# A change to a kernel

A Trainium2 kernel in Tile for eight cores. Each change is traced through the code before it is run; then its result is given, and at the end why.

## The reference

~~~python
import numpy as np
import jax
import jax.numpy as jnp
def _softmax(x, axis=-1):
    return jax.nn.softmax(x, axis=axis)
def _gelu(x):
    return jax.nn.gelu(x, approximate=True)
def _silu(x):
    return jax.nn.silu(x)
def _sigmoid(x):
    return jax.nn.sigmoid(x)
def _layernorm(x, axis=-1, eps=1e-05):
    m = jnp.mean(x, axis=axis, keepdims=True)
    v = jnp.var(x, axis=axis, keepdims=True)
    return (x - m) / jnp.sqrt(v + eps)
def _scatter_add(tgt, idx, src, axis=0):
    return tgt.at[idx].add(src)
def _segment_sum(src, seg, n):
    return jax.ops.segment_sum(src, seg, n)
kernel_name = 'mk_sandwich_d1_jaxref_r8_4c7486'
def setup_float32(seed: int=0):
    np.random.seed(seed)
    _w = jnp.asarray
    def _L0_attn_setup():
        import jax, jax.numpy as jnp
        import numpy as np
        Bsz, L, D, N = (2, 256, 128, 16)
        LN_EPS = 1e-05
        key = jax.random.key(0)
        ks = jax.random.split(key, 5)
        A_log = -jnp.broadcast_to(jnp.log(jnp.arange(1, N + 1, dtype=jnp.float32))[None, :], (D, N))
        return {'x': jax.random.normal(ks[0], (Bsz, L, D), jnp.float32), 'W_dt': jax.random.normal(ks[1], (D, D), jnp.float32) * 0.02, 'b_dt': jnp.zeros((D,), jnp.float32), 'W_B': jax.random.normal(ks[2], (N, D), jnp.float32) * 0.02, 'W_C': jax.random.normal(ks[3], (N, D), jnp.float32) * 0.02, 'D_param': jnp.ones((D,), jnp.float32), 'A_log': A_log, 'gamma': jnp.ones((D,), jnp.float32), 'beta': jnp.zeros((D,), jnp.float32)}
    _L0_attn_in = _L0_attn_setup()
    def _L0_ffn_setup():
        import jax, jax.numpy as jnp
        import numpy as np
        B, S, D, H, E = (2, 256, 128, 512, 8)
        TOP_K = 2
        key = jax.random.key(0)
        ks = jax.random.split(key, 5)
        scale = 0.02
        return {'x': jax.random.normal(ks[0], (B, S, D), dtype=jnp.float32), 'gate_w': jax.random.normal(ks[1], (D, E), dtype=jnp.float32) * scale, 'gate_b': jnp.zeros((E,), dtype=jnp.float32), 'w1': jax.random.normal(ks[2], (E, D, H), dtype=jnp.float32) * scale, 'b1': jnp.zeros((E, H), dtype=jnp.float32), 'w2': jax.random.normal(ks[3], (E, H, D), dtype=jnp.float32) * scale, 'b2': jnp.zeros((E, D), dtype=jnp.float32)}
    _L0_ffn_in = _L0_ffn_setup()
    _d = {'L0_attn_x': _L0_attn_in['x'], 'L0_attn_W_dt': _L0_attn_in['W_dt'], 'L0_attn_b_dt': _L0_attn_in['b_dt'], 'L0_attn_W_B': _L0_attn_in['W_B'], 'L0_attn_W_C': _L0_attn_in['W_C'], 'L0_attn_D_param': _L0_attn_in['D_param'], 'L0_attn_A_log': _L0_attn_in['A_log'], 'L0_attn_gamma': _L0_attn_in['gamma'], 'L0_attn_beta': _L0_attn_in['beta'], 'L0_ffn_gate_w': _L0_ffn_in['gate_w'], 'L0_ffn_gate_b': _L0_ffn_in['gate_b'], 'L0_ffn_w1': _L0_ffn_in['w1'], 'L0_ffn_b1': _L0_ffn_in['b1'], 'L0_ffn_w2': _L0_ffn_in['w2'], 'L0_ffn_b2': _L0_ffn_in['b2']}
    _x0 = _d['L0_attn_x']
    _d['L0_attn_x'] = jax.random.normal(jax.random.fold_in(jax.random.key(0), 1), (8, 512, 128), dtype=_x0.dtype)
    del _x0
    return _d
def reference_float32(L0_attn_x, L0_attn_W_dt, L0_attn_b_dt, L0_attn_W_B, L0_attn_W_C, L0_attn_D_param, L0_attn_A_log, L0_attn_gamma, L0_attn_beta, L0_ffn_gate_w, L0_ffn_gate_b, L0_ffn_w1, L0_ffn_b1, L0_ffn_w2, L0_ffn_b2):
    def _L0_attn_ref(x, W_dt, b_dt, W_B, W_C, D_param, A_log, gamma, beta):
        import jax, jax.numpy as jnp
        import numpy as np
        Bsz, L, D, N = (2, 256, 128, 16)
        LN_EPS = 1e-05
        residual = x
        mu = jnp.mean(x, axis=-1, keepdims=True)
        var = jnp.var(x, axis=-1, keepdims=True)
        xn = (x - mu) * jax.lax.rsqrt(var + LN_EPS) * gamma + beta
        dt = jax.nn.softplus(xn @ W_dt.T + b_dt)
        A = -jnp.exp(A_log)
        B_in = xn @ W_B.T
        C_in = xn @ W_C.T
        A_bar = jnp.exp(dt[..., None] * A)
        Bx = dt[..., None] * B_in[:, :, None, :] * xn[..., None]
        def step(h, inputs):
            a_t, bx_t, c_t = inputs
            h = a_t * h + bx_t
            y_t = jnp.einsum('bn,bdn->bd', c_t, h)
            return (h, y_t)
        h0 = jnp.zeros((x.shape[0], D, N), x.dtype)
        _, ys = jax.lax.scan(step, h0, (jnp.transpose(A_bar, (1, 0, 2, 3)), jnp.transpose(Bx, (1, 0, 2, 3)), jnp.transpose(C_in, (1, 0, 2))))
        y = jnp.transpose(ys, (1, 0, 2)) + D_param * residual
        return y
    def _L0_ffn_ref(x, gate_w, gate_b, w1, b1, w2, b2):
        import jax, jax.numpy as jnp
        import numpy as np
        B, S, D, H, E = (2, 256, 128, 512, 8)
        TOP_K = 2
        gate_logits = jnp.einsum('bsd,de->bse', x, gate_w) + gate_b
        gate_weights = jax.nn.softmax(gate_logits, axis=-1)
        topk_values, topk_indices = jax.lax.top_k(gate_weights, TOP_K)
        hidden = jax.nn.relu(jnp.einsum('bsd,edh->bseh', x, w1) + b1)
        expert_out = jnp.einsum('bseh,ehd->bsed', hidden, w2) + b2
        sel = jnp.take_along_axis(expert_out, topk_indices[..., None], axis=2)
        return jnp.sum(topk_values[..., None] * sel, axis=2)
    x = L0_attn_x
    x = x + _layernorm(_L0_attn_ref(_layernorm(x, axis=-1), L0_attn_W_dt, L0_attn_b_dt, L0_attn_W_B, L0_attn_W_C, L0_attn_D_param, L0_attn_A_log, L0_attn_gamma, L0_attn_beta), axis=-1)
    x = x + _layernorm(_L0_ffn_ref(_layernorm(x, axis=-1), L0_ffn_gate_w, L0_ffn_gate_b, L0_ffn_w1, L0_ffn_b1, L0_ffn_w2, L0_ffn_b2), axis=-1)
    return x
_drawn_inputs = setup_float32
def setup_float32(seed=0):
    import zlib
    import numpy as np
    out = dict(_drawn_inputs(seed))
    spreads = {'L0_attn_b_dt': (0.0, 0.1),
     'L0_attn_D_param': (1.0, 0.2),
     'L0_attn_gamma': (1.0, 0.2),
     'L0_attn_beta': (0.0, 0.1),
     'L0_ffn_gate_b': (0.0, 0.1),
     'L0_ffn_b1': (0.0, 0.1),
     'L0_ffn_b2': (0.0, 0.1)}
    factors = {}
    for name, (base, spread) in spreads.items():
        noise = np.random.default_rng([zlib.crc32(name.encode()), seed]).standard_normal(out[name].shape)
        drawn = base * np.exp(spread * noise) if base else spread * noise
        out[name] = jnp.asarray(drawn.astype(out[name].dtype))
    for name, factor in factors.items():
        out[name] = (out[name] * factor).astype(out[name].dtype)
    return out
def setup_inputs():
    return {k: jnp.asarray(v).astype(jnp.bfloat16) for k, v in setup_float32(0).items()}
def reference(**inputs):
    out = reference_float32(**{k: v.astype(jnp.float32) for k, v in inputs.items()})
    return jax.tree.map(lambda v: v.astype(jnp.bfloat16), out)
~~~

## The kernel

This version passes the check below.

~~~python
from concourse import mybir
import concourse.bass as bass
from concourse.masks import make_identity
from concourse.kernels.custom_comms.mesh import tile_mesh_allgather_device
A = mybir.AluOpType
F = mybir.ActivationFunctionType
f32 = mybir.dt.float32
bf = mybir.dt.bfloat16
hf = mybir.dt.float16
P = 128
L = 512
NS = 16
NE = 8
HT = 4
EPS = 1e-5
GROUPS = [list(range(8))]
CHUNKS = [(0, 128), (128, 128), (256, 128), (384, 128)]
POOL_C = ((2, 1), (2, 2), (3, 0), (3, 1), (3, 2))
AHEAD = 150
PE_B = (8, 0, 0, 0)
def input_shard_spec():
    return {"L0_attn_x": (("core_a", "core_b", "hbm"), None, None)}
def adv(gen, k=1):
    for _ in range(k):
        if next(gen, gen) is gen:
            return
def after(tc, later, earlier):
    pass
def run(gen):
    for _ in gen:
        pass
def chain(*gens):
    for g in gens:
        yield from g
def kernel(tc, ins, outs):
    with tc.sbuf_pool(name="const", bufs=1) as cp, tc.sbuf_pool(name="work", bufs=4) as wp, \
            tc.psum_pool(name="ps", bufs=1) as pp:
        body(tc, ins, outs, cp, wp, pp)
def body(tc, ins, outs, cp, wp, pp):
    nc = tc.nc
    ms = tc.manual_schedule()
    ms.__enter__()
    V, S, G, T = nc.vector, nc.scalar, nc.gpsimd, nc.tensor
    x = ins["L0_attn_x"]
    out = outs[0]
    NC = len(CHUNKS)
    scr = [nc.dram_tensor("bc_scratch0", [1, 2 * NS, P], hf), nc.dram_tensor("bc_scratch1", [NC - 1, 2 * NS, P], hf)]
    x_all = cp.tile([P, L // P, P], bf, name="x_all")
    xt = [x_all[:, t0 // P:(t0 + tl) // P, :] for t0, tl in CHUNKS]
    def load_x(j0, j1):
        nc.sync.dma_start(out=x_all[:, j0:j1, :], in_=x[0, j0 * P:j1 * P, :].rearrange("(j p) d -> p j d", p=P))
    S.preload_act_table_set("natural_log_exp_and_others")
    alog_b = cp.tile([P, NS], bf, name="alog_b")
    wdt = cp.tile([P, P], bf, name="wdt")
    stk = cp.tile([2 * NS + 2, P], bf, name="stk")
    bdt = cp.tile([P, P], bf, name="bdt")
    load_x(0, 1)
    nc.sync.dma_start(out=stk[2 * NS:2 * NS + 1, :], in_=ins["L0_attn_gamma"][:].unsqueeze(0))
    nc.sync.dma_start(out=stk[2 * NS + 1:2 * NS + 2, :], in_=ins["L0_attn_beta"][:].unsqueeze(0))
    nc.sync.dma_start(out=stk[0:NS, :], in_=ins["L0_attn_W_B"][:, :])
    nc.sync.dma_start(out=stk[NS:2 * NS, :], in_=ins["L0_attn_W_C"][:, :])
    nc.sync.dma_start(out=wdt[:], in_=ins["L0_attn_W_dt"][:, :])
    V.memset(bdt[:], 0.0)
    idf = cp.tile([P, P], f32, name="idf")
    make_identity(nc, idf[:])
    nc.gpsimd.dma_start(out=alog_b[:], in_=ins["L0_attn_A_log"][:, :])
    nc.gpsimd.dma_start(out=bdt[0:1, :], in_=ins["L0_attn_b_dt"][:].unsqueeze(0))
    load_x(1, L // P)
    w1r = cp.tile([P, NE, 512], bf, name="w1r")
    w1 = cp.tile([P, NE, 512], hf, name="w1")
    w2 = cp.tile([P, NE, HT, P], bf, name="w2")
    w1v = ins["L0_ffn_w1"].rearrange("e d h -> d e h")
    nc.sync.dma_start(out=w1r[:, 0:4, :], in_=w1v[:, 0:4, :])
    idb = cp.tile([P, P], bf, name="idb")
    idh = cp.tile([P, P], hf, name="idh")
    ones = cp.tile([P, 384], bf, name="ones")
    epsc = cp.tile([P, 2], f32, name="epsc")
    V.memset(ones[:], 1.0)
    mrow = cp.tile([P, P], bf, name="mrow")
    brow = cp.tile([P, NE, P], bf, name="brow")
    xn2_all = cp.tile([P, NC, P], f32, name="xn2_all")
    b2 = cp.tile([P, P], hf, name="b2")
    b2r = cp.tile([NE, P], bf, name="b2r")
    gT = cp.tile([P, NC, P], hf, name="gT")
    b1 = cp.tile([P, 512], bf, name="b1")
    V.memset(b1[:], 0.0)
    G.memset(b2[:], 0.0)
    V.memset(brow[:], 0.0)
    V.memset(epsc[:, 0:1], EPS)
    V.memset(epsc[:, 1:2], EPS * EPS)
    def warm(n):
        wt = pp.tile([P, 2, 256], f32, name="wt", tag="pa", bufs=2)
        for i in range(n):
            T.matmul(wt[:, i % 2, :], lhsT=ones[:, 0:P], rhs=ones[:, 0:256], start=True, stop=True)
    gw_b = cp.tile([P, NE], bf, name="gw_b")
    gwz = cp.tile([P, NE], bf, name="gwz")
    gb_b = cp.tile([1, NE], bf, name="gb_b")
    dbc = cp.tile([P, P], bf, name="dbc")
    nc.gpsimd.dma_start(out=dbc[:], in_=ins["L0_attn_D_param"][:].unsqueeze(0).to_broadcast([P, P]))
    nc.gpsimd.dma_start(out=gw_b[:], in_=ins["L0_ffn_gate_w"][:, :])
    nc.gpsimd.dma_start(out=gwz[:], in_=ins["L0_ffn_gate_w"][0:1, :].to_broadcast([P, NE]))
    nc.gpsimd.dma_start(out=gb_b[0:1, :], in_=ins["L0_ffn_gate_b"][:].unsqueeze(0))
    def rstd_of(var, shape, tag, bias=0, scale=1.0):
        l = wp.tile(shape, f32, name="ln" + tag, tag="ln" + tag)
        S.activation(l[:], var, F.Ln, bias=epsc[:, bias:bias + 1], scale=scale)
        r = wp.tile(shape, f32, name="rs" + tag, tag="rs" + tag)
        S.activation(r[:], l[:], F.Exp, scale=-0.5)
        return r
    st8 = [dict() for _ in CHUNKS]
    JT = L // P
    mv_all = cp.tile([P, JT, 2], f32, name="mv_all")
    r1_all = cp.tile([P, 2, JT], f32, name="r1_all")
    r0_all = cp.tile([P, 2, JT], f32, name="r0_all")
    l_all = cp.tile([P, 2, JT], f32, name="l_all")
    st_all = cp.tile([P, JT, 6], f32, name="st_all")
    for c, (t0, tl) in enumerate(CHUNKS):
        js = slice(t0 // P, (t0 + tl) // P)
        st8[c].update(J=tl // P, js=js, mv=mv_all[:, js, :], r1=r1_all[:, :, js], r0=r0_all[:, :, js], st=st_all[:, js, :])
    def stats(c):
        s = st8[c]
        for j in range(s["J"]):
            V.bn_stats(out=s["st"][:, j, :], in_=xt[c][:, j, :])
        for j in range(s["J"]):
            V.bn_aggr(out=s["mv"][:, j, :], in_=s["st"][:, j, :])
    def rstd1(js):
        S.activation(l_all[:, 0, js], mv_all[:, js, 1], F.Ln, bias=epsc[:, 1:2], scale=1.0 + EPS)
        S.activation(r1_all[:, 0, js], l_all[:, 0, js], F.Exp, scale=-0.5)
        V.scalar_tensor_tensor(r1_all[:, 1, js], mv_all[:, js, 0], -1.0, r1_all[:, 0, js], A.mult, A.mult)
    def rstd0_s(js):
        S.activation(l_all[:, 1, js], mv_all[:, js, 1], F.Ln, bias=epsc[:, 0:1])
        S.activation(r0_all[:, 0, js], l_all[:, 1, js], F.Exp, scale=-0.5)
    def rstd0_v(js):
        V.scalar_tensor_tensor(r0_all[:, 1, js], mv_all[:, js, 0], -1.0, r0_all[:, 0, js], A.mult, A.mult)
    a_all = cp.tile([P, NC, NS, P + 2], hf, name="a_all")
    bx_all = cp.tile([P, NC, NS, P + 2], hf, name="bx_all")
    h_all = cp.tile([P, NC, NS, P + 2], hf, name="h_all")
    G.memset(a_all[:].rearrange("p c n t -> p (c n) t")[:, :, 0:2], 0.0)
    G.memset(xn2_all[:, :, 0], 1.0)
    G.memset(gT[:], 0.0)
    G.memset(bx_all[:].rearrange("p c n t -> p (c n) t")[:, :, 0:2], 0.0)
    def norm_x(c0, c1):
        n = c1 - c0
        xh = cp.tile([P, n, P], hf, name=f"xh{c0}")
        ptx = pp.tile([P, n, P], hf, name="ptx", tag="hp", bufs=2)
        for i in range(n):
            V.tensor_scalar(xh[:, i, :], x_all[:, c0 + i, :], r1_all[:, 0, c0 + i:c0 + i + 1], r1_all[:, 1, c0 + i:c0 + i + 1], A.mult, A.add)
            T.transpose(ptx[:, i, :], xh[:, i, :], idh[:])
        return ptx
    def norm_t(c0, c1, ptx):
        xnT = cp.tile([P, (c1 - c0) * P], hf, name=f"xnT{c0}")
        S.activation(xnT[:].rearrange("d (j p) -> d j p", p=P), ptx[:], F.Identity, scale=gb[:, 0:1], bias=gb[:, 1:2])
        return xnT
    def proj(c0, c1, xnT):
        tl = (c1 - c0) * P
        pd = pp.tile([P, tl], f32, name="pd", tag="hp", bufs=2)
        pb_ = pp.tile([2 * NS, tl], f32, name="pbc", tag="misc")
        pdt, pbc = pd[:], pb_[:]
        T.matmul(pbc, lhsT=wbcT[:], rhs=xnT[:], start=True, stop=True)
        T.matmul(pdt, lhsT=wdtT[:], rhs=xnT[:], start=True, stop=False)
        st8[c0]["pm"] = T.matmul(pdt, lhsT=bdt[:], rhs=ones[:, 0:tl], start=False, stop=True)
        spa = cp.tile([P, tl], f32, name=f"spa{c0}")
        bcs = cp.tile([2 * NS, tl], hf, name=f"bcs{c0}")
        V.tensor_copy(bcs[:], pbc)
        nc.sync.dma_start(out=scr[min(c0, 1)][:, :, :].rearrange("j n t -> n j t"), in_=bcs[:].rearrange("n (j t) -> n j t", t=P))
        S.activation(spa[:], pdt, F.Abs)
        S.activation(spa[:], spa[:], F.Exp, scale=-1.0)
        st8[c0]["ln"] = S.activation(spa[:], spa[:], F.Ln, bias=1.0)
        yield
        dt = cp.tile([P, tl], hf, name=f"dt{c0}")
        V.scalar_tensor_tensor(dt[:], pdt, 0.0, spa[:], A.max, A.add)
        u = cp.tile([P, tl], hf, name=f"u{c0}")
        V.tensor_tensor(u[:], dt[:], xnT[:], A.mult)
        for c in range(c0, c1):
            sl = slice((c - c0) * P, (c - c0 + 1) * P)
            st8[c].update(dt=dt[:, sl], u=u[:, sl], xnT=xnT[:, sl], npe=PE_B[c], nper=4)
        yield
    def bcast(c):
        s = st8[c]
        npe = PE_B[c]
        s["bb"] = cp.tile([P, NS, P], hf, name=f"bb{c}")
        s["cb"] = cp.tile([P, NS, P], hf, name=f"cb{c}")
        src = scr[0][0] if c == 0 else scr[1][c - 1]
        def rd(dst, r0, r1):
            s["last_dma"] = nc.sync.dma_start(out=dst, in_=src[r0:r1, :].unsqueeze(0).to_broadcast([P, r1 - r0, P]))
        if npe < 8:
            rd(s["bb"][:, npe:8, :], npe, 8)
            yield
        rd(s["bb"][:, 8:16, :], 8, 16)
        yield
        for n in (0, 8):
            rd(s["cb"][:, n:n + 8, :], NS + n, NS + n + 8)
            yield
    def decay(c, g):
        s = st8[c]
        pa = pp.tile([P, 4, P], f32, name="pa", tag="pa", bufs=2)
        for i in range(4):
            T.matmul(pa[:, i, :], lhsT=dA[:, 4 * g + i, :], rhs=s["dt"], start=True, stop=True)
        S.activation(a_all[:, c, 4 * g:4 * g + 4, 2:], pa[:], F.Exp)
    def binput(c, g):
        s = st8[c]
        n = 4 * g
        sl = slice(n, n + 4)
        ub = s["u"].unsqueeze(1).to_broadcast([P, 4, P])
        if n < s["npe"]:
            V.tensor_tensor(bx_all[:, c, sl, 2:], s["pb"][g][:], ub, A.mult)
        else:
            s["last_bx"] = G.tensor_tensor(bx_all[:, c, sl, 2:], s["bb"][:, sl, :], ub, A.mult)
    def bpe(c, xnT):
        s = st8[c]
        s["pb"] = []
        for g in range(PE_B[c] // 4):
            pb = pp.tile([P, 4, P], f32, name="pb", tag="eo", bufs=2)
            for i in range(4):
                n = 4 * g + i
                T.matmul(pb[:, i, :], lhsT=wbcT[:, n:n + 1].to_broadcast([P, P]), rhs=xnT, start=True, stop=True)
            s["pb"].append(pb)
    def ydirect(c):
        s = st8[c]
        J, mv, r0 = s["J"], s["mv"], s["r0"]
        yD = cp.tile([P, J, P], f32, name=f"yD{c}")
        for j in range(J):
            d = G.tensor_scalar(yD[:, j, :], xt[c][:, j, :], r0[:, 0, j:j + 1], r0[:, 1, j:j + 1], A.mult, A.add)
            if c == NC - 1:
                after(tc, d, st8[0]["last_bx"])
        G.tensor_tensor(yD[:], yD[:], dbc[:].unsqueeze(1).to_broadcast([P, J, P]), A.mult)
        s.update(yD=yD)
    def scan_g(c, g):
        sl = slice(4 * g, 4 * g + 4)
        fl = lambda t: t[:, c, sl, :].rearrange("p n t -> p (n t)")
        V.tensor_tensor_scan(out=fl(h_all), data0=fl(a_all), data1=fl(bx_all), initial=0.0, op0=A.mult, op1=A.add)
    def carry(c, g):
        sl = slice(4 * g, 4 * g + 4)
        if c + 1 < NC:
            V.tensor_copy(bx_all[:, c + 1, sl, 1], h_all[:, c, sl, P + 1])
    yp_all = pp.tile([P, NC, P], f32, name="yp_all")
    def cmul(c, g):
        s = st8[c]
        sl = slice(g * 4, (g + 1) * 4)
        if g == 0:
            s["ch"] = wp.tile([P, NS, P], hf, name="ch")
        if True:
            eng = G if (c, g) in POOL_C else V
            m = eng.tensor_tensor(s["ch"][:, sl, :], h_all[:, c, sl, 2:], s["cb"][:, sl, :], A.mult)
            if eng is G:
                after(tc, m, st8[NC - 1]["last_bx"])
    def ysum(c, g):
        s = st8[c]
        yp = yp_all[:, c, :]
        if g == 0:
            T.matmul(yp, lhsT=idf[:], rhs=s["yD"][:, 0, :], start=True, stop=False, skip_group_check=True)
        for n in range(g * 4, (g + 1) * 4):
            T.matmul(yp, lhsT=s["ch"][:, n, :], rhs=idh[:], start=False, stop=(n == NS - 1), skip_group_check=True)
    def post(c):
        yield
        s = st8[c]
        t0, tl = CHUNKS[c]
        J = s["J"]
        yp = yp_all[:, c:c + 1, :]
        mvs = cp.tile([P, 3, J, 2], f32, name=f"mvs{c}")
        s6 = cp.tile([P, 3, J, 6], f32, name=f"s6{c}")
        x1 = wp.tile([P, J, P], f32, name="x1")
        if True:
            for j in range(J):
                V.bn_stats(out=s6[:, 0, j, :], in_=yp[:, j, :])
            for j in range(J):
                V.bn_aggr(out=mvs[:, 0, j, :], in_=s6[:, 0, j, :])
            ra = rstd_of(mvs[:, 0, :, 1], [P, J], "a")
        yield
        if True:
            for j in range(J):
                V.scalar_tensor_tensor(x1[:, j, :], yp[:, j, :], ra[:, j:j + 1], xt[c][:, j, :], A.mult, A.add)
            na = wp.tile([P, J], f32, name="na")
            for j in range(J):
                V.bn_stats(out=s6[:, 1, j, :], in_=x1[:, j, :])
            for j in range(J):
                V.bn_aggr(out=mvs[:, 1, j, :], in_=s6[:, 1, j, :])
            rb = rstd_of(mvs[:, 1, :, 1], [P, J], "b")
            V.tensor_tensor(na[:], mvs[:, 0, :, 0], ra[:], A.mult)
        yield
        if True:
            xn2 = xn2_all[:, c:c + 1, :]
            xT = wp.tile([P, J, P], hf, name="xT")
            xTf = wp.tile([P, J, P], f32, name="xTf")
            pxt, pl, pg = pm_all[:, c:c + 1, :], pm_all[:, c:c + 1, 0:NE], pm_all[0:NE, c, :]
            for j in range(J):
                V.tensor_scalar(xn2[:, j, 1:], x1[:, j, 1:], mvs[:, 1, j, 0:1], rb[:, j:j + 1], A.subtract, A.mult)
                T.transpose(pxt[:, j, :], xn2[:, j, :], idf[:])
            S.copy(xT[:], pxt)
            if c == NC - 1:
                V.tensor_copy(xTf[:], pxt)
            else:
                S.copy(xTf[:], pxt)
        yield
        mx = wp.tile([P, J, 8], f32, name="mx")
        nmx = wp.tile([P, J], f32, name="nmx")
        ex = wp.tile([P, J, NE], f32, name="ex")
        sm = wp.tile([P, 2, J], f32, name="sm")
        gt = wp.tile([P, J, NE], f32, name="gt")
        def router():
            for j in range(J):
                T.matmul(pl[:, j, :], lhsT=xTf[:, j, :], rhs=gw[:], start=True, stop=True, skip_group_check=True)
            yield
            for j in range(J):
                V.max(out=mx[:, j, :], in_=pl[:, j, :])
            V.tensor_scalar(nmx[:], mx[:, :, 0], -1.0, None, A.mult)
            for j in range(J):
                S.activation(ex[:, j, :], pl[:, j, :], F.Exp, bias=nmx[:, j:j + 1], accum_out=sm[:, 0, j:j + 1])
            yield
            V.reciprocal(out=sm[:, 1, :], in_=sm[:, 0, :])
            for j in range(J):
                V.scalar_tensor_tensor(gt[:, j, :], pl[:, j, :], mx[:, j, 1:2], ex[:, j, :], A.is_ge, A.mult)
            for j in range(J):
                V.tensor_scalar(gt[:, j, :], gt[:, j, :], sm[:, 1, j:j + 1], None, A.mult)
            T.transpose(pg, gt[:, 0, :], idf[:])
            S.copy(gT[0:NE, c, :], pg)
            yield
        xTv = xT[:].rearrange("p j t -> p (j t)")
        wide = c > 0
        ahead = 2 if wide else 1
        def hidden(e):
            hs = wp.tile([P, HT, tl], hf, name="hs", bufs=4)
            hp = pp.tile([P, HT, tl], f32, name="hp", tag="pa" if wide and e % 2 else "hp", bufs=2)
            for k in range(HT):
                T.matmul(hp[:, k, :], lhsT=w1[:, e, k::HT], rhs=xTv, start=True, stop=True)
            if c == NC - 1 and e == 3:
                V.tensor_scalar(hs[:], hp[:], 0.0, None, A.max)
            else:
                S.activation(hs[:], hp[:], F.Relu)
            return hs
        eos = {}
        egs = [wp.tile([P, NE, P], hf, name=f"eg{j}", tag=f"eg{j}") for j in range(J)]
        def second(e, hs):
            half = e // 4
            for j in range(J):
                if e % 4 == 0:
                    eos[half, j] = pp.tile([P, 4, P], f32, name="eo", bufs=2)
                for k in range(HT):
                    T.matmul(eos[half, j][:, e % 4, :], lhsT=hs[:, k, j * P:(j + 1) * P], rhs=w2[:, e, k, :], start=(k == 0), stop=(k == HT - 1), skip_group_check=True)
        def gate(e0, e1):
            hsl = slice(e0, e1)
            for j in range(J):
                V.tensor_tensor(egs[j][:, hsl, :], eos[e0 // 4, j][:, e0 % 4:e0 % 4 + e1 - e0, :], gt[:, j, hsl].unsqueeze(2).to_broadcast([P, e1 - e0, P]), A.mult)
        rt = router()
        def route():
            if c >= NC - 2:
                if True:
                    adv(rt)
            else:
                adv(rt)
        hss = {}
        for e in range(NE + ahead):
            if e < NE:
                hss[e] = hidden(e)
            if e == (0 if c >= NC - 2 else 1):
                route()
            if e >= ahead:
                second(e - ahead, hss.pop(e - ahead))
            yield
            if e in (2, 3):
                route()
            if e == (3 if c == NC - 1 else 4) + ahead and e < NE + ahead:
                gate(0, 4)
            if e == 5 + ahead and c == NC - 1:
                gate(4, 6)
        gate(6 if c == NC - 1 else 4, 8)
        yield
        z = pp.tile([P, J, P], f32, name="z", tag="pa", bufs=2)
        for j in range(J):
            for e in range(NE):
                if e == 4:
                    T.matmul(z[:, j, :], lhsT=gT[:, c, :], rhs=b2[:], start=False, stop=False, skip_group_check=True)
                T.matmul(z[:, j, :], lhsT=idh[:], rhs=egs[j][:, e, :], start=(e == 0), stop=(e == NE - 1), skip_group_check=True)
        yield
        ob = wp.tile([P, J, P], bf, name="ob")
        for j in range(J):
            V.bn_stats(out=s6[:, 2, j, :], in_=z[:, j, :])
        for j in range(J):
            V.bn_aggr(out=mvs[:, 2, j, :], in_=s6[:, 2, j, :])
        rc = rstd_of(mvs[:, 2, :, 1], [P, J], "c")
        yield
        q = wp.tile([P, J], f32, name="q")
        zn = wp.tile([P, J, P], f32, name="zn")
        for j in range(J):
            V.scalar_tensor_tensor(q[:, j:j + 1], mvs[:, 2, j, 0:1], rc[:, j:j + 1], na[:, j:j + 1], A.mult, A.add)
            V.scalar_tensor_tensor(zn[:, j, :], z[:, j, :], rc[:, j:j + 1], x1[:, j, :], A.mult, A.add)
            V.tensor_scalar(ob[:, j, :], zn[:, j, :], q[:, j:j + 1], None, A.subtract)
        yield
        ev = cp.tile([P, 8, J * P], bf, name=f"ev{c}")
        tile_mesh_allgather_device(tc, ev[:], ob[:].rearrange("p j d -> p (j d)"), "R p f -> S p R f", replica_groups=GROUPS)
        nc.sync.dma_start(out=out[:, t0:t0 + tl, :].rearrange("r p d -> p r d"), in_=ev[:])
        yield
    w2v = ins["L0_ffn_w2"].rearrange("e (p k) d -> p e k d", k=HT)
    def w1_prep(e):
        pw = pp.tile([P, 512], f32, name="pw", tag="eo", bufs=2)
        after(tc, T.matmul(pw[:], lhsT=mrow[:], rhs=w1r[:, e, :], start=True, stop=False), st8[1]["pm"])
        T.matmul(pw[:], lhsT=brow[:, e, :], rhs=b1[:], start=False, stop=True)
        after(tc, S.copy(w1[:, e, :], pw[:]), st8[1]["ln"])
    acol = cp.tile([P, NS], f32, name="acol")
    acoln = cp.tile([P, NS], hf, name="acoln")
    dA = cp.tile([P, NS, P], hf, name="dA")
    gb = cp.tile([P, 2], f32, name="gb")
    wdtT = cp.tile([P, P], hf, name="wdtT")
    wbcT = cp.tile([P, 2 * NS], hf, name="wbcT")
    j0 = st8[0]["js"]
    jr = slice(j0.stop, JT)
    stats(0)
    V.tensor_copy(idb[:], idf[:])
    V.tensor_copy(idh[:], idf[:])
    rstd1(j0)
    warm(10)
    pt2 = pp.tile([P, 2 * NS + 2], bf, name="pt2", tag="misc")
    pt = pp.tile([P, P], bf, name="pt", tag="eo", bufs=2)
    ptx0 = norm_x(0, 1)
    V.tensor_copy(mrow[:], idb[:])
    V.memset(mrow[0:1, :], -1.0)
    V.memset(mrow[0:1, 0:1], 0.0)
    V.tensor_copy(brow[:, :, 0], idb[:, 0:NE])
    T.transpose(pt[:], wdt[:], idb[:])
    T.transpose(pt2[:], stk[:], idb[0:2 * NS + 2, 0:2 * NS + 2])
    V.tensor_copy(gb[:], pt2[:, 2 * NS:2 * NS + 2])
    S.copy(wdtT[:], pt[:])
    S.activation(acol[:], alog_b[:], F.Exp)
    xnT0 = norm_t(0, 1, ptx0)
    S.copy(wbcT[:], pt2[:, 0:2 * NS])
    V.tensor_scalar(acoln[:], acol[:], -1.0, None, A.mult)
    def diag(eng, g):
        sl = slice(4 * g, 4 * g + 4)
        eng.tensor_tensor(dA[:, sl, :], idh[:].unsqueeze(1).to_broadcast([P, 4, P]),
                          acoln[:, sl].unsqueeze(2).to_broadcast([P, 4, P]), A.mult)
    for c in range(1, NC):
        V.bn_stats(out=st_all[:, c, :], in_=x_all[:, c, :])
    diag(G, 1)
    diag(G, 2)
    diag(G, 3)
    warm(2)
    p0 = proj(0, 1, xnT0)
    adv(p0)
    nc.sync.dma_start(out=w1r[:, 4:8, :], in_=w1v[:, 4:8, :])
    diag(V, 0)
    for c in range(1, NC):
        V.bn_aggr(out=mv_all[:, c, :], in_=st_all[:, c, :])
    nc.sync.dma_start(out=b1[0:NE, :], in_=ins["L0_ffn_b1"][:, :])
    bpe(0, xnT0[:])
    warm(3)
    adv(p0)
    rstd1(jr)
    rstd0_s(slice(0, JT))
    decay(0, 0)
    binput(0, 0)
    rstd0_v(slice(0, JT))
    decay(0, 1)
    ptxr = norm_x(1, NC)
    scan_g(0, 0)
    xnTr = norm_t(1, NC, ptxr)
    decay(0, 2)
    for c in range(3):
        ydirect(c)
    b0 = bcast(0)
    run(b0)
    nc.sync.dma_start(out=w2[:, 0:2], in_=w2v[:, 0:2])
    pr = proj(1, NC, xnTr)
    adv(pr)
    nc.sync.dma_start(out=w2[:, 2:4], in_=w2v[:, 2:4])
    nc.sync.dma_start(out=b2r[:], in_=ins["L0_ffn_b2"][:, :])
    binput(0, 1)
    scan_g(0, 1)
    decay(0, 3)
    for g in range(2, 4):
        binput(0, g)
    adv(pr)
    carry(0, 0)
    run(bcast(1))
    b2g = bcast(2)
    adv(b2g, 2)
    nc.sync.dma_start(out=w2[:, 4:8], in_=w2v[:, 4:8])
    run(b2g)
    run(bcast(3))
    pm_all = pp.tile([P, NC, P], f32, name="pm_all", tag="misc")
    def w1p(*es):
        for e in es:
            w1_prep(e)
    cmul(0, 0)
    ydirect(3)
    binput(1, 0)
    decay(1, 0)
    w1p(0, 1)
    scan_g(0, 2)
    carry(0, 1)
    cmul(0, 1)
    ysum(0, 0)
    decay(1, 1)
    w1p(2)
    binput(1, 1)
    scan_g(0, 3)
    carry(0, 2)
    cmul(0, 2)
    carry(0, 3)
    cmul(0, 3)
    ysum(0, 1)
    gw = cp.tile([P, NE], f32, name="gw")
    for g in (2, 3):
        binput(1, g)
    ysum(0, 2)
    ysum(0, 3)
    decay(1, 2)
    w1p(3)
    for c in (2, 3):
        for g in range(4):
            binput(c, g)
            if (c, g) == (2, 0):
                G.tensor_tensor(gw[:], gw_b[:], gwz[:], A.subtract)
                G.tensor_copy(gw[0:1, :], gb_b[:])
                G.tensor_copy(b2[0:NE, :], b2r[:])
    posts = [post(c) for c in range(NC)]
    nop = iter(())
    work = {1: (lambda: w1p(4), lambda: (decay(1, 3), w1p(5)), lambda: (w1p(6), decay(2, 0)), lambda: (w1p(7), decay(2, 1), decay(2, 2))),
            2: (lambda: decay(2, 3), lambda: decay(3, 0), lambda: decay(3, 1), lambda: (decay(3, 2), decay(3, 3))),
            3: (lambda: None,) * 4}
    for c in range(1, NC):
        old = posts[c - 2] if c > 1 else nop
        cur = posts[c - 1]
        if c > 1:
            ysum(c - 1, 3)
        adv(cur)
        scan_g(c, 0)
        carry(c, 0)
        adv(cur)
        work[c][0]()
        adv(old, 2)
        scan_g(c, 1)
        carry(c, 1)
        adv(cur)
        cmul(c, 0)
        cmul(c, 1)
        work[c][1]()
        ysum(c, 0)
        adv(old, c)
        adv(cur)
        scan_g(c, 2)
        carry(c, 2)
        ysum(c, 1)
        adv(cur, 2)
        adv(old, 2)
        work[c][2]()
        cmul(c, 2)
        adv(cur)
        scan_g(c, 3)
        ysum(c, 2)
        work[c][3]()
        adv(cur)
        adv(old)
        carry(c, 3)
        cmul(c, 3)
        adv(old)
        adv(cur)
        adv(old, 2)
    p2, p3 = posts[2:]
    ysum(3, 3)
    for k in range(4):
        adv(p3)
        adv(p2)
    while next(p3, p3) is not p3:
        adv(p2)
    ms.__exit__(None, None, None)
~~~

## The check

Each version is built for the chip and then run in the instruction-level simulator with its race detector on. The run must end, and the outputs must be finite and agree with the reference within bounds. A version can fail by a data race, a semaphore race, a deadlock, NaN or inf, wrong values, a read of memory that it has not written, or a refusal by the build. The simulator fills memory that was never written with NaN and refuses most reads of bytes that still belong to an earlier tile. Tile gives a tile its slot at its first write; tiles of one tag take their slots in the order in which the code first writes them, while other ready work may be reordered; a deadlock over slots is found when the kernel is built.

## Change 1, to the kernel above

~~~diff
--- before.py
+++ after.py
@@ -25,7 +25,9 @@
         if next(gen, gen) is gen:
             return
 def after(tc, later, earlier):
-    pass
+    tc.add_manual_dep(later.ins, earlier.ins.name,
+                      mybir.DependencyInfo(mybir.DependencyClass.NoSync, mybir.DependencyReason.DATA),
+                      reason="issue order")
 def run(gen):
     for _ in gen:
         pass
@@ -236,20 +238,31 @@
     def cmul(c, g):
         s = st8[c]
         sl = slice(g * 4, (g + 1) * 4)
+        yp = yp_all[:, c, :]
         if g == 0:
             s["ch"] = wp.tile([P, NS, P], hf, name="ch")
-        if True:
+            first = T.matmul(yp, lhsT=idf[:], rhs=s["yD"][:, 0, :], start=True, stop=False, skip_group_check=True)
+            if c == 0:
+                after(tc, first, st8[1]["pm"])
+            else:
+                after(tc, first, st8[c - 1]["last_y"])
+        with tc.high_priority(offset=AHEAD):
             eng = G if (c, g) in POOL_C else V
             m = eng.tensor_tensor(s["ch"][:, sl, :], h_all[:, c, sl, 2:], s["cb"][:, sl, :], A.mult)
             if eng is G:
                 after(tc, m, st8[NC - 1]["last_bx"])
-    def ysum(c, g):
-        s = st8[c]
-        yp = yp_all[:, c, :]
-        if g == 0:
-            T.matmul(yp, lhsT=idf[:], rhs=s["yD"][:, 0, :], start=True, stop=False, skip_group_check=True)
-        for n in range(g * 4, (g + 1) * 4):
-            T.matmul(yp, lhsT=s["ch"][:, n, :], rhs=idh[:], start=False, stop=(n == NS - 1), skip_group_check=True)
+            for n in range(g * 4, (g + 1) * 4):
+                s["last_y"] = T.matmul(yp, lhsT=s["ch"][:, n, :], rhs=idh[:], start=False, stop=(n == NS - 1), skip_group_check=True)
+    def scan(c):
+        for g in range(4):
+            scan_g(c, g)
+            if g:
+                carry(c, g - 1)
+                cmul(c, g - 1)
+            yield
+        cmul(c, 3)
+        carry(c, 3)
+        yield
     def post(c):
         yield
         s = st8[c]
@@ -259,14 +272,14 @@
         mvs = cp.tile([P, 3, J, 2], f32, name=f"mvs{c}")
         s6 = cp.tile([P, 3, J, 6], f32, name=f"s6{c}")
         x1 = wp.tile([P, J, P], f32, name="x1")
-        if True:
+        with tc.high_priority(offset=AHEAD):
             for j in range(J):
                 V.bn_stats(out=s6[:, 0, j, :], in_=yp[:, j, :])
             for j in range(J):
                 V.bn_aggr(out=mvs[:, 0, j, :], in_=s6[:, 0, j, :])
             ra = rstd_of(mvs[:, 0, :, 1], [P, J], "a")
         yield
-        if True:
+        with tc.high_priority(offset=AHEAD):
             for j in range(J):
                 V.scalar_tensor_tensor(x1[:, j, :], yp[:, j, :], ra[:, j:j + 1], xt[c][:, j, :], A.mult, A.add)
             na = wp.tile([P, J], f32, name="na")
@@ -277,7 +290,7 @@
             rb = rstd_of(mvs[:, 1, :, 1], [P, J], "b")
             V.tensor_tensor(na[:], mvs[:, 0, :, 0], ra[:], A.mult)
         yield
-        if True:
+        with tc.high_priority(offset=AHEAD):
             xn2 = xn2_all[:, c:c + 1, :]
             xT = wp.tile([P, J, P], hf, name="xT")
             xTf = wp.tile([P, J, P], f32, name="xTf")
@@ -322,7 +335,7 @@
             hp = pp.tile([P, HT, tl], f32, name="hp", tag="pa" if wide and e % 2 else "hp", bufs=2)
             for k in range(HT):
                 T.matmul(hp[:, k, :], lhsT=w1[:, e, k::HT], rhs=xTv, start=True, stop=True)
-            if c == NC - 1 and e == 3:
+            if c == NC - 1 and e in (1, 3):
                 V.tensor_scalar(hs[:], hp[:], 0.0, None, A.max)
             else:
                 S.activation(hs[:], hp[:], F.Relu)
@@ -338,39 +351,34 @@
                     T.matmul(eos[half, j][:, e % 4, :], lhsT=hs[:, k, j * P:(j + 1) * P], rhs=w2[:, e, k, :], start=(k == 0), stop=(k == HT - 1), skip_group_check=True)
         def gate(e0, e1):
             hsl = slice(e0, e1)
+            if c == 0 and e0 == 0:
+                for e in range(e0, e1):
+                    S.activation(egs[0][:, e, :], eos[e // 4, 0][:, e % 4, :], F.Copy, scale=gt[:, 0, e:e + 1])
+                return
             for j in range(J):
                 V.tensor_tensor(egs[j][:, hsl, :], eos[e0 // 4, j][:, e0 % 4:e0 % 4 + e1 - e0, :], gt[:, j, hsl].unsqueeze(2).to_broadcast([P, e1 - e0, P]), A.mult)
         rt = router()
-        def route():
-            if c >= NC - 2:
-                if True:
-                    adv(rt)
-            else:
-                adv(rt)
         hss = {}
         for e in range(NE + ahead):
             if e < NE:
                 hss[e] = hidden(e)
-            if e == (0 if c >= NC - 2 else 1):
-                route()
+            if e == 1:
+                adv(rt)
             if e >= ahead:
                 second(e - ahead, hss.pop(e - ahead))
             yield
             if e in (2, 3):
-                route()
-            if e == (3 if c == NC - 1 else 4) + ahead and e < NE + ahead:
+                adv(rt)
+            if e == 3 + ahead:
                 gate(0, 4)
             if e == 5 + ahead and c == NC - 1:
                 gate(4, 6)
         gate(6 if c == NC - 1 else 4, 8)
-        yield
         z = pp.tile([P, J, P], f32, name="z", tag="pa", bufs=2)
         for j in range(J):
+            T.matmul(z[:, j, :], lhsT=gT[:, c, :], rhs=b2[:], start=True, stop=False, skip_group_check=True)
             for e in range(NE):
-                if e == 4:
-                    T.matmul(z[:, j, :], lhsT=gT[:, c, :], rhs=b2[:], start=False, stop=False, skip_group_check=True)
-                T.matmul(z[:, j, :], lhsT=idh[:], rhs=egs[j][:, e, :], start=(e == 0), stop=(e == NE - 1), skip_group_check=True)
-        yield
+                T.matmul(z[:, j, :], lhsT=idh[:], rhs=egs[j][:, e, :], start=False, stop=(e == NE - 1), skip_group_check=True)
         ob = wp.tile([P, J, P], bf, name="ob")
         for j in range(J):
             V.bn_stats(out=s6[:, 2, j, :], in_=z[:, j, :])
@@ -475,90 +483,47 @@
     nc.sync.dma_start(out=w2[:, 4:8], in_=w2v[:, 4:8])
     run(b2g)
     run(bcast(3))
+    ms.__exit__(None, None, None)
     pm_all = pp.tile([P, NC, P], f32, name="pm_all", tag="misc")
-    def w1p(*es):
-        for e in es:
-            w1_prep(e)
     cmul(0, 0)
     ydirect(3)
     binput(1, 0)
     decay(1, 0)
-    w1p(0, 1)
     scan_g(0, 2)
     carry(0, 1)
     cmul(0, 1)
-    ysum(0, 0)
-    decay(1, 1)
-    w1p(2)
-    binput(1, 1)
     scan_g(0, 3)
     carry(0, 2)
     cmul(0, 2)
+    for e in range(NE):
+        w1_prep(e)
+    decay(1, 1)
+    binput(1, 1)
+    cmul(0, 3)
     carry(0, 3)
-    cmul(0, 3)
-    ysum(0, 1)
     gw = cp.tile([P, NE], f32, name="gw")
+    G.tensor_tensor(gw[:], gw_b[:], gwz[:], A.subtract)
+    G.tensor_copy(gw[0:1, :], gb_b[:])
+    G.tensor_copy(b2[0:NE, :], b2r[:])
     for g in (2, 3):
+        decay(1, g)
         binput(1, g)
-    ysum(0, 2)
-    ysum(0, 3)
-    decay(1, 2)
-    w1p(3)
-    for c in (2, 3):
-        for g in range(4):
-            binput(c, g)
-            if (c, g) == (2, 0):
-                G.tensor_tensor(gw[:], gw_b[:], gwz[:], A.subtract)
-                G.tensor_copy(gw[0:1, :], gb_b[:])
-                G.tensor_copy(b2[0:NE, :], b2r[:])
-    posts = [post(c) for c in range(NC)]
-    nop = iter(())
-    work = {1: (lambda: w1p(4), lambda: (decay(1, 3), w1p(5)), lambda: (w1p(6), decay(2, 0)), lambda: (w1p(7), decay(2, 1), decay(2, 2))),
-            2: (lambda: decay(2, 3), lambda: decay(3, 0), lambda: decay(3, 1), lambda: (decay(3, 2), decay(3, 3))),
-            3: (lambda: None,) * 4}
+    live = [post(0)]
     for c in range(1, NC):
-        old = posts[c - 2] if c > 1 else nop
-        cur = posts[c - 1]
-        if c > 1:
-            ysum(c - 1, 3)
-        adv(cur)
-        scan_g(c, 0)
-        carry(c, 0)
-        adv(cur)
-        work[c][0]()
-        adv(old, 2)
-        scan_g(c, 1)
-        carry(c, 1)
-        adv(cur)
-        cmul(c, 0)
-        cmul(c, 1)
-        work[c][1]()
-        ysum(c, 0)
-        adv(old, c)
-        adv(cur)
-        scan_g(c, 2)
-        carry(c, 2)
-        ysum(c, 1)
-        adv(cur, 2)
-        adv(old, 2)
-        work[c][2]()
-        cmul(c, 2)
-        adv(cur)
-        scan_g(c, 3)
-        ysum(c, 2)
-        work[c][3]()
-        adv(cur)
-        adv(old)
-        carry(c, 3)
-        cmul(c, 3)
-        adv(old)
-        adv(cur)
-        adv(old, 2)
-    p2, p3 = posts[2:]
-    ysum(3, 3)
-    for k in range(4):
-        adv(p3)
-        adv(p2)
-    while next(p3, p3) is not p3:
-        adv(p2)
-    ms.__exit__(None, None, None)
+        for g, _ in enumerate(scan(c)):
+            if c == 1 and g < 4:
+                decay(2, g)
+                binput(2, g)
+            for p in live:
+                adv(p, 4)
+            if c == 1 and g < 4:
+                decay(3, g)
+                binput(3, g)
+        live.append(post(c))
+        adv(live[-1])
+    for p in live[:-2]:
+        run(p)
+    p1, p2 = live[-2:]
+    adv(p2, 4)
+    run(p1)
+    run(p2)
~~~

### Trace

1. Hunks in the diff's order.
- `after` becomes a NoSync edge through `tc.add_manual_dep`.
- `cmul` absorbs `ysum`: it writes the `yp_all` bank, adds a `first` matmul with an edge, and puts its work under `high_priority`. A `scan(c)` generator is new.
- Three `if True:` blocks in `post` become `high_priority(offset=AHEAD)`.
- Chunk 3's expert 1 relu moves to the vector engine.
- `gate(0, 4)` of chunk 0 moves to the scalar engine. The router steps and gate trips move, touching tag `eo` and `gt`.
- The `z` group starts with the `b2` matmul, and two yields go.
- `ms.__exit__` moves up to just before `pm_all`. The main loop is rewritten, which touches tags `pa`, `hp`, `eo`, `misc` and every chunk's order.

2. Edges of `after`. Does any `earlier` come later in the code, or not exist yet?
- `first` of chunk 0 names `st8[1]["pm"]`, set in `proj(1, NC, ...)` by the first `adv(pr)`.
- `w1_prep` names the same `pm`, and also `st8[1]["ln"]`, set in that same step.
- `ydirect(3)` names `st8[0]["last_bx"]`. `PE_B[0]` is 8, so groups 0 and 1 take the vector branch; groups 2 and 3 take the GpSimd branch and set it before `ydirect(3)`.
- The GpSimd `cmul` calls are only for chunks 2 and 3 and name `st8[3]["last_bx"]`. `binput(3, g)` runs for g = 0..3 inside the c = 1 loop, before `scan(2)` begins, so it is the last one.
- `first` of chunk c names `st8[c - 1]["last_y"]`. `cmul(c-1, 3)` precedes `cmul(c, 0)`.
Every edge points backward in code order and joins instructions of one engine (T to T, S to S, G to G). No cycle can come from them.

3. The `yp_all` bank. It holds 4 x 128 fp32 = 2 KiB, one bank, so a `start=True` for chunk c clears the bits of all four chunks. Can it fall inside chunk c-1's sixteen additions?
The edge puts `first` behind `last_y`, the n = 15 matmul of `cmul(c-1, 3)`, and the accumulations of one chunk write the same bytes and so keep their order. The Trainium skill's TensorE page says matmuls start and complete in program order, so a NoSync edge suffices between these matmuls, which all use the full 128 rows. The PSUM page says only bits are cleared, not data, so chunk c-1's finished sum stays readable. No partial sum is lost.

4. Readers of that bank. `post(0)` reads `yp` in its second and third steps. In the c = 1 loop at g = 0, `adv(p, 4)` runs steps 1 to 4, before `cmul(1, 0)` at g = 1. For later chunks, step 1 runs at the append and steps 2 to 5 at g = 0 of the next scan. The reads precede the next `first` in code, and Tile serializes two engines on one bank within a tensor. No collision.

5. The scan's order. `scan(1)` emits scan_g 0; scan_g 1, carry 0, cmul 0; scan_g 2, carry 1, cmul 1; scan_g 3, carry 2, cmul 2; then cmul 3, carry 3. `carry(1, 3)` precedes `scan(2)`. For chunk 0, scan groups 0 and 1 and `carry(0, 0)` lie in the manual part. Groups 2 and 3 follow, with carries 1, 2 and 3 before `scan(1)`.
Decays: `(1,0)`, `(1,1)`, then `(1,2)` and `(1,3)` precede `scan(1)`; `decay(2, g)` and `decay(3, g)` run at g = 0..3 of it. The `binput` calls match. Every scan has its `a_all`, `bx_all` and carry column first. `cb` is filled by `bcast` for all chunks, and `yD` for chunk 3 by `ydirect(3)`.

6. How the posts advance. Chunk 0: steps 1 to 4 are the norms, 5 to 13 the nine expert trips, 14 gates and `z`, 15 `ob`, 16 the gather, 17 the end. Five scan yields give 20 advances, so it ends in trip g = 4. Chunks 1 and 2 have ten expert trips and end at 18; one advance plus twenty is 21, so each ends inside the next scan. At the end `live[-2:]` is post 2, already finished, and post 3, which has had one step; `adv(p2, 4)` and `run(p2)` finish it. All four run to the end and no two posts overlap in code.

7. Router and gate. The router has three yields: logits, softmax, gates with `gT`. It advances at e = 1 before its yield, then after the yields of e = 2 and 3. Is `gt` written before `gate(0, 4)`? Chunk 0 has `ahead` = 1, so the gate is after the yield of e = 4; the others have it at e = 5. Both follow router step three. `second(3)` runs at e = 4 and e = 5 respectively, so the gated bank is complete. For chunk 3, `gate(4, 6)` at e = 7 follows `second(5)`, and `gate(6, 8)` follows the loop. All eight columns of `egs` are covered before `z`.

8. Slots. Could automatic order find a cycle?
- `eo`, 2 slots: `pt`, two `pb`, eight `pw`, then two `eo` per post. `pb` is read by `binput(0, 0)` and `(0, 1)` before any `pw`. The gate on half 0 precedes `second(4)`, the first write of half 1.
- `hp`, 2 slots: `ptx`, `pd`, `ptxr`, the second `pd`, then hidden tiles read at once by the relu.
- `pa`, 2 slots: decays are read at once by Exp. `z` of post 0 is written at step 14 and last read at step 15, both inside trip g = 3, before `decay(3, 3)`. Later `z` tiles are read before the next post's odd experts.
- `misc`, 1 slot: the second `pbc` is read by `tensor_copy(bcs...)` before `pm_all` is first written.
- `hs` has 4 slots and at most three live in code order. Other `wp` tags have four slots for four chunks.
Code order is itself a legal schedule and the edges agree with it; no slot cycle is visible.

9. Interleaved groups in an `eo` bank, now that order is automatic. For chunk 3, expert 1's relu is on the vector engine and expert 0's on the scalar engine, so `hs` of 1 might be ready first. Could `second(0)`'s `start` fall between `second(1)`'s four matmuls and clear their bits? That would give wrong sums. Tile gives two TensorE instructions on one bank of a tensor queue order, so they stay in traced order, and within `second` each group of four is traced whole. The same closes the two-matmul `pw` groups.

10. New operands. `S.activation(..., F.Copy, scale=gt[:, 0, e:e + 1])` reads PSUM, writes fp16 to SBUF, and takes a [128, 1] fp32 scale; the Trainium skill's ScalarE page allows per-partition pointer scale and PSUM operands. Whether the builder takes that scale with Copy is not in the printed lines, though nothing stated forbids it. The vector relu for expert 1 has one PSUM input.
`z` starts with `gT` times `b2`: `gT` was zeroed and its rows 0..7 copied in router step three; `b2` was zeroed and filled by `G.tensor_copy(b2[0:NE, :], b2r[:])` before any post. `start=True` is now on that matmul and `start=False` on all eight others, which write the same bytes. The sum is unchanged.

11. `gw` is written by two GpSimd operations before `live = [post(0)]`, ahead of the first router. `w1` is prepared for all eight experts before it too; `w2` loads are all in the manual part. `AHEAD` is already defined. The four gathers now fall under automatic scheduling; the helper's body is left out, and the code shows only data dependences through `ob` and `ev`.

12. No failing line was found. The riskiest access is chunk c's `start=True` into the shared `yp_all` bank, closed by queue order on one bank, which `after(tc, first, st8[c - 1]["last_y"])` repeats. Second is the automatic order of the `eo` groups, closed by queue order on one bank. What remains open is the builder's treatment of a partial manual schedule and the gathers. The forecast is a pass.

Verdict before the run: it passes the check (chance of passing: 80 in 100).

### Result

The version passed the check.

## Why change 1 passed

A near version gave wrong values:

~~~text
AssertionError: relative error 4.998724e-01 > 2e-2
assert 0.4998723689972476 < 0.02
~~~

From that version to this one (the hunks that bear on the fault; 6 others are left out):

~~~diff
--- before.py
+++ after.py
@@ -339,37 +352,32 @@
         def gate(e0, e1):
             hsl = slice(e0, e1)
+            if c == 0 and e0 == 0:
+                for e in range(e0, e1):
+                    S.activation(egs[0][:, e, :], eos[e // 4, 0][:, e % 4, :], F.Copy, scale=gt[:, 0, e:e + 1])
+                return
             for j in range(J):
                 V.tensor_tensor(egs[j][:, hsl, :], eos[e0 // 4, j][:, e0 % 4:e0 % 4 + e1 - e0, :], gt[:, j, hsl].unsqueeze(2).to_broadcast([P, e1 - e0, P]), A.mult)
         rt = router()
-        def route():
-            if c >= NC - 2:
-                if True:
-                    adv(rt)
-            else:
-                adv(rt)
         hss = {}
         for e in range(NE + ahead):
             if e < NE:
                 hss[e] = hidden(e)
-            if e == (0 if c >= NC - 2 else 1):
-                route()
+            if e == 1:
+                adv(rt)
             if e >= ahead:
                 second(e - ahead, hss.pop(e - ahead))
+            yield
             if e in (2, 3):
-                route()
-            yield
-            if e == (3 if c == NC - 1 else 4) + ahead and e < NE + ahead:
+                adv(rt)
+            if e == 3 + ahead:
                 gate(0, 4)
             if e == 5 + ahead and c == NC - 1:
                 gate(4, 6)
         gate(6 if c == NC - 1 else 4, 8)
-        yield
         z = pp.tile([P, J, P], f32, name="z", tag="pa", bufs=2)
         for j in range(J):
+            T.matmul(z[:, j, :], lhsT=gT[:, c, :], rhs=b2[:], start=True, stop=False, skip_group_check=True)
             for e in range(NE):
-                if e == 4:
-                    T.matmul(z[:, j, :], lhsT=gT[:, c, :], rhs=b2[:], start=False, stop=False, skip_group_check=True)
-                T.matmul(z[:, j, :], lhsT=idh[:], rhs=egs[j][:, e, :], start=(e == 0), stop=(e == NE - 1), skip_group_check=True)
-        yield
+                T.matmul(z[:, j, :], lhsT=idh[:], rhs=egs[j][:, e, :], start=False, stop=(e == NE - 1), skip_group_check=True)
         ob = wp.tile([P, J, P], bf, name="ob")
         for j in range(J):
@@ -476,89 +484,46 @@
     run(b2g)
     run(bcast(3))
+    ms.__exit__(None, None, None)
     pm_all = pp.tile([P, NC, P], f32, name="pm_all", tag="misc")
-    def w1p(*es):
-        for e in es:
-            w1_prep(e)
     cmul(0, 0)
     ydirect(3)
     binput(1, 0)
     decay(1, 0)
-    w1p(0, 1)
     scan_g(0, 2)
     carry(0, 1)
     cmul(0, 1)
-    ysum(0, 0)
-    decay(1, 1)
-    w1p(2)
-    binput(1, 1)
     scan_g(0, 3)
     carry(0, 2)
     cmul(0, 2)
+    for e in range(NE):
+        w1_prep(e)
+    decay(1, 1)
+    binput(1, 1)
+    cmul(0, 3)
     carry(0, 3)
-    cmul(0, 3)
-    ysum(0, 1)
     gw = cp.tile([P, NE], f32, name="gw")
+    G.tensor_tensor(gw[:], gw_b[:], gwz[:], A.subtract)
+    G.tensor_copy(gw[0:1, :], gb_b[:])
+    G.tensor_copy(b2[0:NE, :], b2r[:])
     for g in (2, 3):
+        decay(1, g)
         binput(1, g)
-    ysum(0, 2)
-    ysum(0, 3)
-    decay(1, 2)
-    w1p(3)
-    for c in (2, 3):
-        for g in range(4):
-            binput(c, g)
-            if (c, g) == (2, 0):
-                G.tensor_tensor(gw[:], gw_b[:], gwz[:], A.subtract)
-                G.tensor_copy(gw[0:1, :], gb_b[:])
-                G.tensor_copy(b2[0:NE, :], b2r[:])
-    posts = [post(c) for c in range(NC)]
-    nop = iter(())
-    work = {1: (lambda: w1p(4), lambda: (decay(1, 3), w1p(5)), lambda: w1p(6), lambda: (w1p(7), decay(2, 0))),
-            2: (lambda: decay(2, 1), lambda: (decay(2, 2), decay(2, 3)), lambda: decay(3, 0), lambda: decay(3, 1)),
-            3: (lambda: (decay(3, 2), decay(3, 3)), lambda: None, lambda: None, lambda: None)}
+    live = [post(0)]
     for c in range(1, NC):
-        old = posts[c - 2] if c > 1 else nop
-        cur = posts[c - 1]
-        if c > 1:
-            ysum(c - 1, 3)
-        adv(cur)
-        scan_g(c, 0)
-        carry(c, 0)
-        adv(cur)
-        work[c][0]()
-        adv(old, 2)
-        scan_g(c, 1)
-        carry(c, 1)
-        adv(cur)
-        cmul(c, 0)
-        cmul(c, 1)
-        if c > 2:
-            adv(posts[c - 3], 2)
-        work[c][1]()
-        ysum(c, 0)
-        adv(old, c)
-        adv(cur)
-        scan_g(c, 2)
-        carry(c, 2)
-        ysum(c, 1)
-        adv(cur, 2)
-        adv(old, 2)
-        work[c][2]()
-        cmul(c, 2)
-        adv(cur)
-        scan_g(c, 3)
-        ysum(c, 2)
-        work[c][3]()
-        adv(cur)
-        adv(old)
-        carry(c, 3)
-        cmul(c, 3)
-        adv(cur)
-    p2, p3 = posts[2:]
-    ysum(3, 3)
-    for k in range(4):
-        adv(p3)
-        adv(p2)
-    while next(p3, p3) is not p3:
-        adv(p2)
-    ms.__exit__(None, None, None)
+        for g, _ in enumerate(scan(c)):
+            if c == 1 and g < 4:
+                decay(2, g)
+                binput(2, g)
+            for p in live:
+                adv(p, 4)
+            if c == 1 and g < 4:
+                decay(3, g)
+                binput(3, g)
+        live.append(post(c))
+        adv(live[-1])
+    for p in live[:-2]:
+        run(p)
+    p1, p2 = live[-2:]
+    adv(p2, 4)
+    run(p1)
+    run(p2)
~~~

The rule comes from the code: `adv` runs a generator only as many steps as it is told, so a `post` that is not driven to its end never emits its last store. That is the place most easily broken here, and the near version broke it.

There `post(1)` has 19 yields: 4, ten expert trips, then one each after the gate, `z`, the statistics, `ob` and the gather. It got 9 advances as `cur` in c = 2 and 2 + 3 + 2 + 1 = 8 as `old` in c = 3, which makes 17. The tail drives only `p2, p3 = posts[2:]`, and `adv(posts[c - 3], 2)` helps only `post(0)`. So chunk 1's `ob`, its `tile_mesh_allgather_device` and its store to `out` were never emitted. One quarter of the output left at zero would give a norm error of sqrt(1/4) = 0.5, close to the message's 0.4998724. That the buffer read as zero and that the error is a norm ratio are likely, not printed.

The version after the change gives posts 0 to 2 enough steps inside the scans (`adv(p, 4)` five times per scan) and closes all with `for p in live[:-2]:` / `run(p)`, `run(p1)`, `run(p2)`. The kernel before the change was protected by `old` getting 11 advances in c = 3, so `post(1)` reached 20.

The trace in hindsight. The forecast was right. Step 6 decided it: it counted the yields and advances of each post and closed with "All four run to the end", which is exactly what the near version lacks for chunk 1. Recounted, chunk 0 ends at step 17 with 20 advances, chunks 1 and 2 at 18 with 21. Step 12 ranked the `yp_all` start flag as riskiest instead, a risk that queue order on one bank already closes; `after(tc, first, st8[c - 1]["last_y"])` only repeats that order. The pass settles, for the builder and simulator, the doubts of steps 10 to 12: Copy with a per-partition scale, the partial manual schedule, and the gathers, whose helper body is left out. It settles nothing about the chip.

To carry over. When a change regroups generator steps or moves a main loop, count each generator's yields against the advances it is given, and confirm that the loop and the tail together drive every one to its final store.
